# A change to a kernel

A Trainium2 kernel in raw Bass. Each change is traced through the code before it is run; then its result is given, and at the end why.

## The inputs

The reference program's inputs, by name, type and shape:

~~~text
L0_attn_a_x: float32 [4, 1024, 256]
L0_attn_a_w_qkv: float32 [256, 768]
L0_attn_a_w_out: float32 [256, 256]
L0_attn_b_W_k: float32 [256, 256]
L0_attn_b_W_v: float32 [256, 256]
L0_attn_b_W_q: float32 [256, 256]
L0_ffn_router_w: float32 [8, 256]
L0_ffn_router_bias: float32 [8]
L0_ffn_sw1: float32 [256, 512]
L0_ffn_sw3: float32 [256, 512]
L0_ffn_sw2: float32 [512, 256]
L0_ffn_ew1: float32 [8, 256, 256]
L0_ffn_ew2: float32 [8, 256, 256]
L1_attn_a_w_qkv: float32 [256, 768]
L1_attn_a_b_qkv: float32 [768]
L1_attn_a_w_out: float32 [256, 256]
L1_attn_a_b_out: float32 [256]
L1_attn_b_qkv_w: float32 [768, 256]
L1_attn_b_proj_w: float32 [256, 256]
L1_attn_b_proj_b: float32 [256]
L1_attn_b_kernel_q: float32 [4]
L1_attn_b_kernel_k: float32 [4]
L1_attn_b_kernel_v: float32 [4]
L1_attn_b_gamma_freq: float32 [256]
L1_attn_b_theta_freq: float32 [1]
L1_attn_b_phase: float32 [256]
L1_ffn_n1_w: float32 [256]
L1_ffn_qkv_w: float32 [768, 256]
L1_ffn_o_w: float32 [256, 256]
L1_ffn_n2_w: float32 [256]
L1_ffn_gate_w: float32 [8, 256]
L1_ffn_up_w: float32 [1024, 256]
L1_ffn_down_w: float32 [256, 1024]
~~~

## The kernel

This version passes the check below. Parts that the changes do not touch are left out, as marked.

~~~python
import concourse.bass as bass
from concourse import mybir
from contextlib import ExitStack
from math import erf, exp, pi, sqrt
F32 = mybir.dt.float32
BF16 = mybir.dt.bfloat16
U32 = mybir.dt.uint32
ALU = mybir.AluOpType
ACT = mybir.ActivationFunctionType
AX = mybir.AxisListType
P = 128
B, S, D = 4, 1024, 256
NT = B * S // P
TB = S // P
# ... lines 15 to 1033 left out
def live(h):
    return 0 <= h < HEADS
# ... lines 1036 to 1045 left out
def softmax_heads(core, name, qk_dram, v_dram, o_dram, *, causal):
# ... lines 1047 to 1051 left out
    with Stage(core, name) as st:
# ... lines 1053 to 1093 left out
        NCH = len(chunks)
        assert NMAX == 3 * NCH and [len(w) for w in by_width] == [2, 2, 2, 6]
# ... lines 1096 to 1114 left out
        def _(sp):
# ... lines 1116 to 1140 left out
            def emit(s, at):
                if s >= 1 and s + 2 < NQ:
                    coming = at(lambda s: s + 2)
                    sp.wait_ge(pt_used, at(lambda s: s * NCH))
# ... lines 1145 to 1168 left out
        def _(pe):
# ... lines 1170 to 1195 left out
            def transposed(s, at, j, p):
# ... lines 1197 to 1201 left out
                if s > 0 or j > 0:
                    pe.wait_ge(pt_full, at(lambda s: s * 2 * NCH + 2 * j + p - 1))
# ... lines 1204 to 1213 left out
            def values(s, at, back, j):
# ... lines 1215 to 1218 left out
                pe.wait_ge(pt_full, at(lambda s: (s - back) * 2 * NCH + 2 * j + 2))
                for h in range(4):
                    last = nc.tensor.matmul(ov[32 * h:32 * h + VW, (q % 4) * P:(q % 4 + nb) * P],
                                            v[:, (s - back) % RING, h, kb * VW:(kb + 1) * VW],
                                            pt[:, j % PT, h, 0:nb * P],
                                            start=j in (0, SECOND), stop=j in (SECOND - 1, NCH - 1))
# ... lines 1225 to 1227 left out
            def emit(s, at):
# ... lines 1229 to 1232 left out
                for j in range(NCH):
# ... lines 1234 to 1240 left out
                    if j < 2 and s >= 1:
                        values(s, at, 1, j - 2 + NCH)
# ... lines 1243 to 1246 left out
        def _(act):
# ... lines 1248 to 1256 left out
            def out(s, at, back, second):
                act.wait_ge(pt_used, at(lambda s: (s - back) * NCH + (NCH if second else SECOND)))
# ... lines 1259 to 1264 left out
            def emit(s, at):
                def exponentials(j, p):
                    act.wait_ge(sct_full, at(lambda s: s * 2 * NCH + 2 * j + p + 1))
                    if p == 0 and (s > 0 or j >= PT):
                        act.wait_ge(pt_used, at(lambda s: s * NCH + j + 1 - PT))
# ... lines 1270 to 1276 left out
                for j in range(NCH):
# ... lines 1278 to 1434 left out
BUSY = TB - 1
def sampled(t):
    return 0, t * P, t
def topk_heads(core, name, qk_dram, v_dram, o_dram, tables):
# ... lines 1439 to 1443 left out
    with Stage(core, name) as st:
# ... lines 1445 to 1450 left out
        cut = st.sb("cut", [P, 2, OFF[TB]], BF16)
# ... lines 1452 to 1464 left out
        tab = st.sb("tab", [P, 4, BUSY])
        half = st.sb("half", [P, BUSY])
        slope = st.sb("slope", [P, 4, BUSY])
        far_off, move, part_of = (st.sb(n, [P, BUSY]) for n in ("far_off", "move", "part_of"))
        above = st.sb("above", [P, OFF[TB] - P], BF16)
        signs = st.sb("signs", [P, OFF[TB] - P], BF16)
        stats = st.sb("stats", [P, 4, BUSY, 6])
        at_now = st.sb("at_now", [P, 4, 2, BUSY])
        bracket = st.sb("bracket", [P, 4, 2, 2, BUSY])
        reach = st.sb("reach", [P, 4, 2, 2, BUSY])
        signed = st.sb("signed", [P, 4, BUSY])
        count = st.sb("count", [P, BUSY])
        below = st.sb("below", [P, 4, BUSY, 9])
        rank = st.sb("rank", [P, 9])
        hit = st.sb("hit", [P, BUSY, 9])
        side = st.sb("side", [P, 2, 1, BUSY])
        diff = st.sb("diff", [P, 2, 2, BUSY])
        gap = st.sb("gap", [P, 2, BUSY])
        step = st.sb("step", [P, 2, BUSY])
        far = st.sb("far", [P, BUSY])
# ... lines 1485 to 1503 left out
        for s in range(HEADS + 3):
            fills += [("tile", s, t) for t in range(TB) if live(s)]
            if live(s - 3):
                fills += [("rest", s - 3, 0), ("rest", s - 3, 1), ("bad", s - 3)]
                fills += [("rest", s - 3, i) for i in range(2, BUSY)]
# ... lines 1509 to 1513 left out
        NCH = len(groups)
# ... lines 1515 to 1525 left out
        for s in range(TOTAL):
            sct_fills += [("rows", s - 3, k) for k in range(3) if live(s - 3)]
            sct_fills += [("chunk", s - 4, j) for j in range(NCH) if live(s - 4)]
        sct_place = {f: n for n, f in enumerate(sct_fills)}
        @block.sync
        def _(sp):
# ... lines 1532 to 1536 left out
            def emit(s, at):
                if live(s - 3):
                    old = at(lambda s: s - 3)
                    if live(s - 4):
                        sp.wait_ge(pt_used, at(lambda s: ONE + 3 + (s - 4) * NCH))
# ... lines 1542 to 1544 left out
                if live(s + 2):
                    coming = at(lambda s: s + 2)
                    if live(s):
# ... lines 1548 to 1551 left out
                if live(s - 4):
# ... lines 1553 to 1561 left out
                if live(s - 2):
# ... lines 1563 to 1566 left out
                sp.sem_inc(sem, ONE)
            load(0, qa[:, 0, :], 0, qa_in[0])
            load(1, ka[:, 0, :], 0, qa_in[0])
            load(0, qa[:, 1, :], 1, qa_in[1])
            load(1, ka[:, 1, :], 1, qa_in[1])
            slots_of(sp, LEAD, UNROLL, LOOPED, TOTAL, emit)
            for i in range(2):
                sp.wait_ge(o_out[i], ONE + 8 * 16 * (HEADS // 2))
        @block.tensor
        def _(pe):
            pe.sem_inc(pt_used, ONE + 3)
            pe.wait_ge(ones_set, 1)
            pe.wait_ge(consts_set, 2)
            def emit(s, at):
                def score_matmuls(n, q, k, t, more):
                    w, diag = (t + 1) * P, t * P
                    for lo in range(0, w, 512):
                        hi = min(w, lo + 512)
                        has = lo <= diag < hi
                        last = nc.tensor.matmul(sc[:, n % 2, lo:hi], q[:, t * P:(t + 1) * P], k[:, lo:hi],
                                                start=True, stop=not has and not more)
                        if has:
                            last = nc.tensor.matmul(sc[:, n % 2, diag:diag + P], core.ident_bf[:], core.above[:],
                                                    start=False, stop=not more)
                        if more:
                            last = nc.tensor.matmul(sc[:, n % 2, lo:hi], gone[:], above[:, OFF[t] - P + lo:OFF[t] - P + hi],
                                                    start=False, stop=True)
                    return last
                def score_tile(t):
                    if t == 0:
                        pe.wait_ge(qa_in[s % 2], at(lambda s: (s // 2 + 1) * 12 * 16))
                    pe.wait_ge(sc_free, at(lambda s: ONE + place["tile", s, t]))
                    score_matmuls(place["tile", s, t], qa[:, s % 2], ka[:, s % 2], t, False).then_inc(sc_full, 1)
                def rest(i):
                    h2, t = (s - 3) % 2, i + 1
                    if i == 0:
                        pe.wait_ge(qb_in[h2], at(lambda s: ((s - 3) // 2 + 1) * 12 * 16))
                    pe.wait_ge(sc_free, at(lambda s: ONE + place["rest", s - 3, i]))
                    pe.wait_ge(above_full, at(lambda s: (s - 3) * BUSY + i + 1))
                    score_matmuls(place["rest", s - 3, i], qb[0:QK_ROWS, h2], kb[0:QK_ROWS, h2], t, True).then_inc(sc_full, 1)
                def count_bad():
                    n = place["bad", s - 3]
                    pe.wait_ge(sc_free, at(lambda s: ONE + place["bad", s - 3]))
                    pe.wait_ge(bad_full, at(lambda s: s - 2))
                    nc.tensor.matmul(sc[0:1, n % 2, 0:TB], ones_col[:], bad[:], start=True, stop=True).then_inc(sc_full, 1)
                def rows(k):
                    n = sct_place["rows", s - 3, k]
                    if k == 0:
                        pe.wait_ge(mpart_full, at(lambda s: s - 2))
                    pe.wait_ge(sct_done, at(lambda s: ONE + sct_place["rows", s - 3, k]))
                    for i, t in enumerate(row_tiles[k]):
                        last = nc.tensor.matmul(sct[96:128, n % SCT, i * P:(i + 1) * P], mpart[:, (s - 3) % 2, t, :],
                                                core.ident_bf[:], start=True, stop=True)
                    last.then_inc(sct_full, 1)
                def transposed(j):
                    h2, n = (s - 4) % 2, sct_place["chunk", s - 4, j]
                    if j == 0:
                        pe.wait_ge(cut_full, at(lambda s: (s - 3) * TB))
                    pe.wait_ge(sct_done, at(lambda s: ONE + sct_place["chunk", s - 4, j]))
                    col = 0
                    for k, t0, m in groups[j]:
                        nc.tensor.matmul(sct[:, n % SCT, col:col + m * P], kb[:, h2, k * P:(k + 1) * P],
                                         qb[:, h2, t0 * P:(t0 + m) * P], start=col == 0, stop=False)
                        col += m * P
                    for i, (k, t) in enumerate(blocks[j]):
                        block_out = sct[:, n % SCT, i * P:(i + 1) * P]
                        if k == t == 0:
                            nc.tensor.matmul(block_out, core.ident_bf[:], core.below[:], start=False, stop=False)
                        last = nc.tensor.matmul(block_out, cut[:, h2, OFF[t] + k * P:OFF[t] + (k + 1) * P], drop[:],
                                                start=False, stop=i == 3)
                    last.then_inc(sct_full, 1)
                def values(j):
                    h2 = (s - 4) % 2
                    if j == 0:
                        pe.wait_ge(v_in[h2], at(lambda s: ((s - 4) // 2 + 1) * 16))
                        pe.wait_ge(o_done, at(lambda s: ONE + s - 4))
                    pe.wait_ge(sct_done, at(lambda s: ONE + 2 + sct_place["chunk", s - 4, j] + 1))
                    for i, (k, t) in enumerate(blocks[j]):
                        last = nc.tensor.matmul(ov[32 * (t % 4):32 * (t % 4) + VW, h2, t // 4, :],
                                                v[:, h2, k * VW:(k + 1) * VW],
# ... lines 1647 to 1659 stand in the diff
                            values(j - 2)
                    if live(s - 3) and j == 5:
                        rest(0)
                        rest(1)
                if live(s - 4):
                    values(NCH - 2)
                    values(NCH - 1)
                if live(s - 3):
                    count_bad()
                    for i in range(2, BUSY):
                        rest(i)
            slots_of(pe, LEAD, UNROLL, LOOPED, TOTAL, emit)
        @block.scalar
        def _(act):
            act.sem_inc(sct_done, ONE + 2)
            act.sem_inc(o_done, ONE + 1)
            def emit(s, at):
                def counts(r, h, head):
                    def tile(i):
                        if i == 0:
                            act.drain()
                            act.wait_ge(guessed[r], at(lambda s: head(s) + 1))
                        t = i + 1
                        last = nc.scalar.activation(signs[:, OFF[t] - P:OFF[t + 1] - P], scores[:, h % 4, OFF[t]:OFF[t + 1]],
                                                    ACT.Sign, bias=at_now[:, h % 4, 0, i:i + 1], scale=-1.0,
                                                    accum_out=signed[:, h % 4, i:i + 1])
                        if i == BUSY - 1:
                            last.then_inc(counted[r], 1)
                    return [(tile, i) for i in range(BUSY)] if live(h) else []
                def rows(k):
                    n, w = sct_place["rows", s - 3, k], len(row_tiles[k]) * P
                    lo = row_tiles[k][0] * P
                    act.wait_ge(sct_full, at(lambda s: sct_place["rows", s - 3, k] + 1))
                    nc.scalar.activation(qb[QK_ROWS:KM, (s - 3) % 2, lo:lo + w], sct[96:99, n % SCT, 0:w],
                                         ACT.Copy).then_inc(sct_done, 1)
                def exponentials(j):
                    n = sct_place["chunk", s - 4, j]
                    act.wait_ge(sct_full, at(lambda s: sct_place["chunk", s - 4, j] + 1))
                    act.wait_ge(pt_used, at(lambda s: ONE + (s - 4) * NCH + j))
                    nc.scalar.activation(pt[:, ((s - 4) * NCH + j) % PT, :], sct[:, n % SCT, :], ACT.Exp).then_inc(sct_done, 1)
                def heads_out():
                    act.wait_ge(pt_used, at(lambda s: ONE + 3 + (s - 3) * NCH))
                    act.wait_ge(o_out[s % 2], at(lambda s: ONE + (s // 2 - 2) * 8 * 16))
                    nc.scalar.activation(o[:, s % 2], ov[:, s % 2], ACT.Copy).then_inc(o_done, 1)
# ... lines 1704 to 1718 stand in the diff
                    heads_out()
                run(c1[2:])
                run(counts(3, s - 2, lambda s: s - 2))
            slots_of(act, LEAD, UNROLL, LOOPED, TOTAL, emit)
        @block.gpsimd
        def _(pool):
            g = nc.gpsimd
            g.memset(minus_one[:], -1.0)
            g.memset(half[:], 0.5)
            for i, sign in enumerate((-1.0, 1.0)):
                g.memset(reach[:, :, i, 1, :], sign * 2 * SPAN)
            g.memset(ones_col[:], 1.0)
            g.memset(mpart[:], 0.0)
            pool.drain()
            g.memset(kb[QK_ROWS:KM, :, :], 1.0)
            pool.drain()
            for t in (gone, drop):
                g.memset(t[:], 0.0).then_inc(consts_zero, 1)
            pool.drain().then_inc(ones_set, 1)
            pool.wait_ge(consts_zero, 2)
            for t, value in ((gone, GONE), (drop, NEG)):
                g.affine_select(out=t[:], in_=t[:], compare_op=ALU.not_equal, fill=value, base=0,
                                pattern=[[-1, P]], channel_multiplier=1).then_inc(consts_set, 1)
            pool.wait_ge(tab_in, 32)
            WINDOW = (2 * (HI - AIM) + 0.5) ** 2
            def emit(s, at):
                at_step = at
                def correct(r, h, head):
                    if not live(h):
                        return
                    h4 = h % 4
                    now, br = at_now[:, h4], bracket[:, h4]
                    at, off = now[:, 0, :], now[:, 1, :]
                    both = now.rearrange("p (a b) t -> p a b t", a=1).to_broadcast([P, 2, 2, BUSY])
                    sides = side[:].to_broadcast([P, 2, 2, BUSY])
                    low, high = (ALU.is_gt, ALU.is_le) if r == 0 else (ALU.is_le, ALU.is_gt)
                    pool.wait_ge(counted[r], at_step(lambda s: head(s) + 1))
                    g.tensor_tensor(off, signed[:, h4, :], tab[:, 2, :], ALU.add)
                    pool.drain()
                    g.tensor_scalar(side[:, 0, 0, :], off, 0.0, None, low)
                    g.tensor_scalar(side[:, 1, 0, :], off, 0.0, None, high)
                    g.tensor_tensor(far_off[:], off, off, ALU.mult)
                    if r == 0:
                        g.tensor_tensor(move[:], off, slope[:, h4, :], ALU.mult)
                        pool.drain()
                        g.tensor_tensor(diff[:], reach[:, h4], sides, ALU.mult)
                        g.tensor_scalar(far_off[:], far_off[:], WINDOW, None, ALU.is_gt)
                        pool.drain()
                        g.tensor_tensor(br, both, diff[:], ALU.add)
                        g.tensor_tensor(move[:], move[:], far_off[:], ALU.mult)
                        pool.drain()
                        g.tensor_tensor(at, at, move[:], ALU.add).then_inc(guessed[1], 1)
                        return
                    g.tensor_tensor(diff[:], both, br, ALU.subtract)
                    pool.drain()
                    g.tensor_tensor(diff[:], diff[:], sides, ALU.mult)
                    g.tensor_scalar(far_off[:], far_off[:], WINDOW, None, ALU.is_gt)
                    pool.drain()
                    g.tensor_tensor(br, br, diff[:], ALU.add)
                    pool.drain()
                    g.tensor_tensor(gap[:], br[:, 0], br[:, 1], ALU.subtract)
                    g.tensor_tensor(move[:], br[:, 0, 0, :], at, ALU.subtract)
                    pool.drain()
                    g.tensor_tensor(part_of[:], gap[:, 1, :], minus_one[:, 0:BUSY], ALU.pow)
                    g.tensor_tensor(gap[:, 0, :], gap[:, 0, :], far_off[:], ALU.mult)
                    g.tensor_tensor(move[:], move[:], far_off[:], ALU.mult)
                    pool.drain()
                    g.tensor_tensor(gap[:, 0, :], gap[:, 0, :], br[:, 0, 1, :], ALU.mult)
                    g.tensor_tensor(move[:], at, move[:], ALU.add)
                    pool.drain()
                    g.tensor_tensor(part_of[:], part_of[:], gap[:, 0, :], ALU.mult)
                    pool.drain()
                    if r == ROUNDS - 1:
                        g.tensor_tensor(below[:, h4, :, 8], move[:], part_of[:], ALU.subtract).then_inc(guessed[r + 1], 1)
                    else:
                        g.tensor_tensor(at, move[:], part_of[:], ALU.subtract).then_inc(guessed[r + 1], 1)
                def guess():
                    pool.wait_ge(head_full, at(lambda s: s + 1))
                    h4 = s % 4
                    now, part = at_now[:, h4], stats[:, s % 4]
# ... lines 1799 to 1814 left out
                def split_maxima():
                    cols = [mpart[:, s % 2, :, i] for i in range(3)]
                    if live(s - 4):
# ... lines 1818 to 1828 left out
                if live(s):
                    guess()
                if live(s - 2):
# ... lines 1832 to 1837 left out
        def _(dve):
            dve.sem_inc(sc_free, ONE + 1)
            def emit(s, at):
                if live(s):
# ... lines 1842 to 1849 left out
                    for i in range(BUSY):
# ... lines 1851 to 1853 left out
                if not live(s - 3):
# ... lines 1855 to 1870 left out
                for i in range(BUSY):
# ... lines 1872 to 1881 left out
                nc.vector.tensor_scalar(bad[:, 0:BUSY], far[:], (HI - AIM + 0.25) ** 2, 0.0, ALU.is_gt, ALU.add,
                                        accum_out=bad[:, BUSY:TB])
                first_tile_max(1)
                dve.drain().then_inc(bad_full, 1)
                for i in range(BUSY):
# ... lines 1887 to 1903 left out
                rank_b = rank[:].rearrange("p (t r) -> p t r", t=1).to_broadcast([P, BUSY, 9])
                count_b = count[:].rearrange("p (t r) -> p t r", r=1).to_broadcast([P, BUSY, 9])
# ... lines 1906 to 1911 left out
                any_bad = dve.value_load(bad_head[0:1, BUSY:TB], min_val=0, max_val=P * BUSY)
# ... lines 1913 to 2143 left out
def shape_tables(np):
# ... lines 2145 to 2162 left out
    tabs = np.zeros((4, P, BUSY), np.float32)
# ... lines 2164 to 2197 left out
def kernel(**inputs):
    import numpy as np
    import concourse.bacc as bacc
    from concourse.bass_utils import run_bass_kernel_spmd as run
# ... lines 2202 to 2207 left out
    r = run(nc, [{f"in_{k}": v for k, v in arrays.items()}], core_ids=[0])
    return r.results[0]["out"].reshape(B, S, D)
~~~

## The check

Each version is built for the chip and then run in the instruction-level simulator with its race detector on. The run must end, and the outputs must be finite and agree with the reference within bounds. A version can fail by a data race, a semaphore race, a deadlock, NaN or inf, wrong values, a read of memory that it has not written, or a refusal by the build. The simulator fills memory that was never written with NaN and refuses most reads of bytes that still belong to an earlier tile.

## Change 1, to the kernel above

~~~diff
--- before.py
+++ after.py
@@ -1647,13 +1647,12 @@
                                                 pt[:, ((s - 4) * NCH + j) % PT, i * P:(i + 1) * P],
                                                 start=first[t % 4] == (j, i), stop=last_of[t % 4] == (j, i))
                     last.then_inc(pt_used, 1)
-                if live(s):
-                    for t in range(TB):
-                        score_tile(t)
                 if live(s - 3):
                     for k in range(3):
                         rows(k)
                 for j in range(NCH):
+                    if live(s) and j < TB:
+                        score_tile(j)
                     if live(s - 4):
                         transposed(j)
                         if j >= 2:
@@ -1704,15 +1703,15 @@
                 def run(steps):
                     for f, i in steps:
                         f(i)
-                run(counts(0, s - 1, lambda s: s - 1))
                 if live(s - 3):
                     for k in range(3):
                         rows(k)
-                c2 = counts(2, s - 2, lambda s: s - 2)
+                c0 = counts(0, s - 1, lambda s: s - 1)
                 for j in range(NCH):
                     if live(s - 4):
                         exponentials(j)
-                    run(c2[j * BUSY // NCH:(j + 1) * BUSY // NCH])
+                    run(c0[j * BUSY // NCH:(j + 1) * BUSY // NCH])
+                run(counts(2, s - 2, lambda s: s - 2))
                 c1 = counts(1, s - 1, lambda s: s - 1)
                 run(c1[:2])
                 if live(s - 4):
~~~

### Trace

1. The hunks, in order.
- PE, first hunk: the block that issued all eight `score_tile(t)` before `rows(k)` is removed. `score_tile(j)` is issued inside `for j in range(NCH)` when `j < TB`. It touches PSUM `sc[:, n % 2]`, `qa`, `ka`, `sc_free`, `sc_full` and `qa_in`.
- ACT, second hunk: `counts(0, s - 1)` moves from before `rows(k)` into the chunk loop, in slices.
- ACT, same hunk: `counts(2, s - 2)` moves from the chunk loop to a whole run after it. Both touch `signs`, `signed`, `guessed` and `counted`.

2. Loop sizes. A causal head with TB = 8 has 8*9/2 = 36 blocks, and `stop=i == 3` shows four blocks to a chunk, so NCH = 9. The guard `j < TB` fits: trips 0..7 issue tiles and trip 8 issues none. All eight tiles are therefore still issued, each once. The count is unchanged; only the position differs.

3. ACT order. `c0[j * BUSY // NCH:(j + 1) * BUSY // NCH]` with BUSY = 7 and NCH = 9 gives bounds 0,0,1,2,3,3,4,5,6,7, so all seven steps run once. The `i == 0` step keeps its `act.drain()` and its wait on `guessed[0]`. `signs` is rewritten by ACT only in the printed lines, and each head's `signed[:, h % 4]` is separate for heads s-1 and s-2. `counts(1, s - 1)` still follows `counts(0, s - 1)`. The Pool's calling order of `correct` is left out, so whether this regrouping delays a round cannot be settled from it; no fault is established here.

4. Fill numbering for `sc`. The list `fills` appends for each s the eight entries `("tile", s, t)`, then `("rest", s - 3, 0)`, `("rest", s - 3, 1)`, `("bad", s - 3)`, then rests 2..6. The line that builds `place` is left out, but `place[...]` serves as the buffer number (`n % 2`) and as the wait value, as the printed `sct_place` does with its list.
- s = 0: tiles 0..7.
- s = 1: tiles 8..15.
- s = 2: tiles 16..23.
- s = 3: tiles 24..31, rest 0 is 32, rest 1 is 33, bad is 34, rests 2..6 are 35..39.
The change does not edit this list.

5. Free count. The vector engine begins with `dve.sem_inc(sc_free, ONE + 1)`. A fill n waits for `ONE + n`, so it needs n - 1 earlier fills released. That agrees with two buffers: fill n reuses the buffer of fill n - 2, so fills 0..n-2 must be gone. The individual release increments are left out; one per fill is what the constants encode.

6. First trips, s = 0. `live(-3)` and `live(-4)` are false, so trips 0..7 only issue tiles 0..7, with waits ONE+0 through ONE+7. The order matches `fills`. s = 1 and s = 2 behave the same way. Does anything break here? No, PE order and fill order coincide.

7. Trip s = 3, the first with both `live(s)` and `live(s - 3)`. PE first issues `rows(0..2)`, whose `mpart_full` wait concerns head 0. That wait's producer is partly hidden, yet its head finished its tiles at s = 0. Then:
- j = 0..5 issue tiles 24..29.
- At j = 5, after tile 29, the unchanged lines `if live(s - 3) and j == 5: rest(0); rest(1)` run.
- Tiles 30 and 31 belong to j = 6 and j = 7, later on this queue.

8. Can `rest(0)` pass? It executes `pe.wait_ge(sc_free, ... ONE + place["rest", s - 3, 0])` = ONE + 32. PE has issued fills 0..29, thirty in all. With every one released, `sc_free` is ONE + 1 + 30 = ONE + 31. The missing increment is the release of fill 30, tile 6 of head 3, whose matmuls stand behind this very wait on PE. The vector engine cannot release fill 30 before its `sc_full` increment, which only PE gives.

9. Could the queue run around the wait? The Trainium skill, in TensorE: Matmul & The Clock Gate, says only LDWEIGHTS may be pulled ahead; MATMULs stay in program order. `score_tile(6)` cannot slip past the blocked wait. In the earlier order all eight tiles preceded the loop, so fills 30 and 31 were already issued at j = 5 and the wait could be met.

10. Remaining place. `transposed(j)` and `values(j - 2)` use `sct`, `pt` and `ov`, separate from `sc`; interleaving tiles with them shares no printed buffer. No fault precedes s = 3.

11. Weighing: the circular wait at s = 3, j = 5 is certain on every schedule: PE waits for a release of a fill that PE itself issues later. The ACT regrouping is only unsettled and comes second. The forecast is that the run stops with the tensor engine stuck on `sc_free` and the other engines waiting behind it.

Verdict before the run: it deadlocks (chance of passing: 3 in 100).

### Result

The version deadlocked.

~~~text
DeadlockException: Deadlock detected!
simulate(): machine quiescent with 22 timeline(s) still parked — deadlock:
  core 0 I-19534: parked on SemWait { wait: SyncWait { sync_type: semaphore, id: 171, ant_name: Some("attn_b_heads_sc_full"), wait_mode: sem_ge_imm, wait_value: Some(32), wait_reg: None }, receive_overhead_ns: 0 }
  core 0 I-20444: parked on SemWait { wait: SyncWait { sync_type: semaphore, id: 172, ant_name: Some("attn_b_heads_sc_free"), wait_mode: sem_ge_imm, wait_value: Some(33), wait_reg: None }, receive_overhead_ns: 12 }
  core 0 I-23074: parked on SemWait { wait: SyncWait { sync_type: semaphore, id: 178, ant_name: Some("attn_b_heads_guessed3"), wait_mode: sem_ge_imm, wait_value: Some(2), wait_reg: None }, receive_overhead_ns: 8 }
  core 0 I-24277: parked on SemWait { wait: SyncWait { sync_type: semaphore, id: 173, ant_name: Some("attn_b_heads_head_full"), wait_mode: sem_ge_imm, wait_value: Some(4), wait_reg: None }, receive_overhead_ns: 35 }
[cut]
~~~

## Trying a fix

Step 8 found it: `sc_free` at 33 is the wait of `rest(0)`, fill 32, while fills 30 and 31 stand behind it; `sc_full` at 32 also lacks them. The repair issues both rests after all tiles, ahead of `count_bad()`, keeping `fills` order without stalling chunk 8.

~~~diff
--- before.py
+++ after.py
@@ -1658,11 +1658,10 @@
                         if j >= 2:
                             values(j - 2)
-                    if live(s - 3) and j == 5:
-                        rest(0)
-                        rest(1)
                 if live(s - 4):
                     values(NCH - 2)
                     values(NCH - 1)
                 if live(s - 3):
+                    rest(0)
+                    rest(1)
                     count_bad()
                     for i in range(2, BUSY):
~~~

PE now issues tiles 24 to 31, then fills 32, 33, 34 and the remaining rests, so each `sc_free` wait asks only for earlier fills. Chunks of head s - 4 use nothing from the moved rests. The remaining risk is the ACT regrouping: `counts(0, s - 1)` now ends after `exponentials(8)`, and the Pool's call order is partly hidden. Putting the rests after the chunks keeps chunk 8 clear of `above_full`, which makes a second circular wait unlikely. Chance of passing: 87 in 100.

The patched version passed the check.

The run confirms that issuing the rests after every tile ends the deadlock; the patched version was not run on a chip. It cures the fault and keeps both hunks, though neither was tested alone. `rest(0)` and `rest(1)` are no longer issued among the later chunks and now stand behind even `values(NCH - 1)`, later than the fill order asks. That `sc_full` at 32 lacks both fills rests on left-out lines.

## Why change 1 failed

The deciding rule comes from the code: each `sc_free` wait value counts fills in list order, so PE has to issue the fills in that order. In the first kernel the full `score_tile` loop ahead of the chunk loop protected the `j == 5` line. The Trainium skill keeps MATMULs in program order (TensorE: Matmul & The Clock Gate), so a chip would hang too; not run.

The trace in hindsight. The forecast was right. Steps 7 and 8 decided it, and both hold.

Step 4 took the numbering of `place` from the printed `sct_place`, and step 5 inferred one release per fill. The stall agrees with both, though ONE = 1 is itself read off the message. Step 2 inferred NCH = 9 because the building of `groups` is left out. Step 3 left the regrouped ACT rounds open. The patched version keeps that regrouping, so it is no fault under this check.

To carry over. When fills of a shared buffer ring are spread through a loop, list every fill the engine issues, including unchanged ones at a fixed trip, and compare that order with the list that numbers the waits.
